# A change to a kernel

A Trainium2 kernel in raw Bass. Each change is traced through the code before it is run; then its result is given, and at the end why.

## The inputs

From the reference program:

~~~python
kernel_name = 'mk_conv_preact_d4_conv_nchw16_r2_52a106'
~~~

The reference program's inputs, by name, type and shape:

~~~text
x: float32 [8, 16, 64, 64]
L0_conv_W: float32 [4, 4, 48, 48, 3, 3]
L0_conv_b: float32 [4, 4, 48]
L1_conv_weight: float32 [16, 16, 3, 3]
L2_conv_base_weight: float32 [16, 16, 9, 9]
L2_conv_spline_weight: float32 [16, 16, 9, 9, 8]
L2_conv_spline_scaler: float32 [16, 16, 9, 9]
L2_conv_bias_weight: float32 [16]
L3_conv_combinator: float32 [16, 144]
L3_conv_bias: float32 [16]
~~~

## The kernel

This version passes the check below. Parts that the changes do not touch are left out, as marked.

~~~python
from contextlib import ExitStack
import numpy as np
import concourse.bass as bass
from concourse import mybir
P = 128
C = 16
WD = 64
HT = 64
PIX = 512
B = 8
K3 = 3
NG = 3
KC = K3 * C
TAPS = 9
TRIPLE = 3
HALO = 2 * C
YI = 8
YB = 8
BASES = 8
NJ = 2
FEATS = BASES + 1
CB_COLUMNS = 48
GROUP = 4
KAN_SETS = 2
ROUNDS = KAN_SETS * B
PAIRS = 5
RQ = 16
RX = 32
RW = RX + 1
TS = RQ * RW
EVEN = (RQ + 1) * RW
PATCH = EVEN + TS
HOFF = EVEN
SEG = 1 + EVEN + TS
LEAD = 1 + TS
HALF = B // 2
PIECE = 2 * SEG
SLOTS_K = 4
SLOTS_F = 3
SLOTS_S = 3
SLOTS_O = 4
STORE_LAG = 4
SLOTS_1 = 3
SSLOT = 2 * SEG + 1
TOP = 1 + EVEN
RIGHT, UP, DOWN = range(3)
GN_EPS = 1e-5
class Cell:
    def __init__(self, k, n_in, outs):
        self.k, self.n_in, self.outs = k, n_in, outs
        self.m = len(outs)
        self.kind = f"{n_in}{self.m}"
        self.pieces = 2 if self.kind == "33" else 1
        self.chunks = {3: 4, 2: 2, 1: 1}[self.m]
        self.rows = 6 * C if self.m == 3 else P
        self.in_rows = 4 * C if n_in == 1 else P
        self.stores = 0 if outs[0][1] is None else {3: 1, 2: 2, 1: 4}[self.m]
        self.halves = 2 if self.kind == "33" else 1
# ... lines 59 to 75 left out
ROW_AT = (0, EVEN, RW)
def shifted(seg, s, dx):
    x = s + dx - 1
    return seg[x % 2] + 1 + (x - x % 2) // 2
# ... lines 80 to 111 left out
COPIES = {"33": [(1, 2 * LEAD, 2 * LEAD, 2 * LEAD), (0, 2 * LEAD, 3 * LEAD, LEAD - 1),
# ... lines 113 to 117 left out
COLUMNS = {"33": 4 * LEAD, "13": 2 * SEG, "12": PATCH, "22": PATCH, "21": PATCH, "31": 2 * PATCH}
OWN_COLUMNS = {"33": 2 * LEAD, "31": PATCH}
W_AT = {5: 0, 9: 0, 6: 1056, 10: 1056, 1: 2112, 2: 2592, 13: 3072,
        4: 5760, 8: 5760, 7: 6784, 11: 6784, 0: 7808, 3: 7808, 14: 5760, 12: 8576, 15: 8576}
WA_SIZE = 8576 + 12 * P
W2_SIZE = 2 * (FEATS + PAIRS) * 2 * P
CLEARS = [(0, 1536), (1536, 3072), (3072, 4416), (4416, 5760), (5760, W2_SIZE)]
L3_AT = W2_SIZE
def build(nc, x, l0w, l0b, l1w, l2base, l2spline, l2scale, l2bias, l3w, l3bias, consts, out):
    F32, F32R = mybir.dt.float32, mybir.dt.float32r
    ALU, ACT = mybir.AluOpType, mybir.ActivationFunctionType
    cells = lattice()
    NC = len(cells)
    STEPS = NC * B
# ... lines 132 to 137 left out
    LAT = nc.dram_tensor("lattice", (n_rows, 2 * SEG), F32, kind="Internal").ap()
    LATS = LAT.rearrange("x (s f) -> (x s) f", s=2)
    TP = {}
    for cell in cells:
        columns = 288 if cell.m == 3 else 512
        if cell.kind == "31":
            TP[cell.k] = [nc.dram_tensor(f"taps{cell.k}{g}", (2, 2, n, C, 2, columns), F32, kind="Internal").ap()
                          for g, n in (("a", 2), ("b", 1))]
        else:
            shape = (2, 4, cell.n_in, C, columns) if cell.m == 3 else (2, 2, cell.n_in, C, 2, columns)
            TP[cell.k] = [nc.dram_tensor(f"taps{cell.k}", shape, F32, kind="Internal").ap()]
    TPK = nc.dram_tensor("taps_kan", (2, 2, KC, FEATS * 4 * C), F32, kind="Internal").ap()
# ... lines 150 to 155 left out
    TOTP, TOTCH = pieces_before[-1], chunks_before[-1]
# ... lines 157 to 161 left out
        user.update((q, s) for q in halves)
        halves_before.append(halves_before[s] + cell.halves)
        copied_before.append(copied_before[s] + (cell.pieces if COPIES[cell.kind] else 0))
    def piece_step(i):
        return max(s for s in range(STEPS) if pieces_before[s] <= i)
    def chunks_to(i):
        s = piece_step(i)
        return chunks_before[s] + cells[s // B].chunks * (i - pieces_before[s] + 1) // cells[s // B].pieces
    TURN_STEPS = {(k, 2): f"cell{k + 2}" for k in range(9)}
    TURN_STEPS.update({(9, 0): "cell11", (9, 3): "cell12", (10, 2): "cell13", (11, 2): "cell14", (12, 2): "cell15"})
    TURN_STEPS.update({(5, 5): "circular", (9, 6): "conv", (10, 5): "kan"})
    RAW_STEPS = {(k, 4): k + 3 for k in range(9)}
    RAW_STEPS.update({(8, 6): 12, (9, 4): 13, (10, 0): 14, (10, 6): 15})
    TURNS = ["cell0", "cell1"] + [TURN_STEPS[step] for step in sorted(TURN_STEPS)]
    TURN_AT = {name: n + 1 for n, name in enumerate(TURNS)}
# ... lines 177 to 183 left out
    EVENTS = []
# ... lines 185 to 188 left out
    EVENT_AT = {event: n + 2 for n, event in enumerate(EVENTS)}
    ctx = ExitStack()
    with ctx:
        def sb(name, shape, dt=F32):
            return ctx.enter_context(nc.sbuf_tensor(name, shape, dt))
        def sem(name):
            return ctx.enter_context(nc.semaphore(name))
        X = sb("X", [P, B, PIX])
        S = sb("S", [P, SLOTS_K * PIECE + SLOTS_S * SSLOT])
        F = sb("F", [P, SLOTS_F * 2 * PIECE], F32R)
        WA = sb("WA", [P, WA_SIZE], F32R)
        WX = sb("WX", [P, 8 * P + 1600], F32R)
        W3 = sb("W3", [P, 2, 4, P], F32R)
        KS = sb("KS", [P, 1782])
        RAW = [sb(f"RAW{i}", [NG * C, NG * C * 9]) for i in range(2)]
        RAW_ONE = [sb(f"RAW_ONE{i}", [C, C * 9]) for i in range(2)]
        KAN = sb("KAN", [P, FEATS * K3, KC])
        OT = sb("OT", [4 * C, 2, RQ, WD])
        G = sb("G", [P, P])
        CB = sb("CB", [P, CB_COLUMNS])
        IDF = sb("IDF", [NG * C, NG * C])
        BN_IN = sb("BN_IN", [NG * C, C])
        BN_REP = sb("BN_REP", [NG * C, YI, C])
        BIAS = sb("BIAS", [P, NC])
        OB_IN = sb("OB_IN", [2, C])
        OB_REP = sb("OB_REP", [2, YI, C])
        OB = sb("OB", [P, 2])
        STATS = sb("STATS", [P, B, 6])
        MV = sb("MV", [P, B, 2])
        GM = sb("GM", [P, B, 2])
        NV = sb("NV", [P, B])
        VE = sb("VE", [P, B])
        SIDE = CB[:, BASES + 3:BASES + 5]
        OWN = CB[:, BASES + 5 + YI:BASES + 5 + 2 * YI]
        REP = CB[:, BASES + 5 + 2 * YI:BASES + 5 + 2 * YI + C]
        TWOS = sb("TWOS", [P, 1])
        NHALF = sb("NHALF", [P, B])
        RS = sb("RS", [P, B])
        NBI = sb("NBI", [P, B])
        EDGE = sb("EDGE", [P, 4, BASES])
        EDGE_HI = sb("EDGE_HI", [P, BASES], F32R)
        EDGE_ROW = sb("EDGE_ROW", [P, PAIRS - 1, 2])
        W1 = WX[:, 0:8 * P].rearrange("p (a t m) -> p a t m", a=2, m=P)
        WT = WX[0:KC, 8 * P:8 * P + 1600].rearrange("p (a f) -> p a f", a=2)
        flat = S[:, :]
        ST = flat[:, SLOTS_K * PIECE:SLOTS_K * PIECE + SLOTS_S * SSLOT].rearrange("p (z f) -> p z f", z=SLOTS_S)
        XROW = flat[:, 0:HALF * RQ * WD].rearrange("p (i y w) -> p i y w", i=HALF, w=WD)
        XS = KS[:, 0:3 * TOP].rearrange("p (z f) -> p z f", z=3)
        FP = F[:, :].rearrange("p (s a f) -> p s a f", s=SLOTS_F, a=2)
        FZ = F[:, :].rearrange("p (s f) -> p s f", s=SLOTS_F)
        F1 = FZ[:, :, 2 * PATCH:2 * PATCH + 4 * TS].rearrange("p s (a f) -> p s a f", a=2)
        KAN_FLAT = KAN[:, :, :].rearrange("p q k -> p (q k)")
        NS1 = [KAN_FLAT[:, r * TS:(r + 1) * TS] for r in range(2)]
        NS = [KS[:, r * TS:(r + 1) * TS] for r in range(2)]
        SILU = KS[:, 2 * TS:3 * TS]
        NS3 = KAN_FLAT[:, 0:TS]
        FR = FZ[:, :, 0:4 * TS].rearrange("p s (t a f) -> p s t a f", t=2, a=2)
        FL = FZ[:, :, 2 * PATCH:2 * PATCH + 4 * TS].rearrange("p s (t a f) -> p s t a f", t=2, a=2)
        GROUP_TILES = (FR[:, 0:2], FL[:, 0:2])
        FS = WX[:, 0:4 * TS].rearrange("p (s a f) -> p s a f", s=2, a=2)
        AA = [flat[:, 4 * i * TS:(4 + 4 * i) * TS] for i in range(2)]
# ... lines 250 to 254 left out
        def wide(a):
            return a.rearrange("p (y w) -> p y w", w=RW)
        def pixels(a):
            return a.rearrange("p (y w) -> p y w", w=RX)
        def feature(t):
            return GROUP_TILES[t // GROUP][:, t % 2, t % GROUP // 2] if t < BASES else FR[:, 2, 0]
        def halo_pair(g):
            return FL[:, 2] if g == 0 else FS
        def halo_tile(t):
            return halo_pair(t // 2)[:, t % 2] if t < PAIRS - 1 else FR[:, 2, 1]
        def l3_slot(b):
            return L3S[max(0, b - B + 3)]
        PB = [ctx.enter_context(nc.psum_tensor(f"PB{i}", [P, 512], F32)) for i in range(8)]
        OUT_BANK = PB[0:2]
        SPLINE_BANK = (PB[5], PB[6], PB[0])
        RING_BANK = PB[3:7]
        LAST_BANK = PB[3:5]
        BIAS_BANK = PB[0]
        STAT_BANK = (PB[7], PB[2])
        TR_BANK = PB[7]
# ... lines 275 to 290 left out
        w2_clear = sem("w2_clear")
        wa_clear = sem("wa_clear")
        ns_clear = sem("ns_clear")
        ns3_clear = sem("ns3_clear")
# ... lines 295 to 299 left out
        w_loaded = [sem("w_loaded0"), sem("w_loaded1")]
        w1_loaded, w2_loaded, w3_loaded = sem("w1_loaded"), sem("w2_loaded"), sem("w3_loaded")
        mv_ready = sem("mv_ready")
        group_ready = sem("group_ready")
# ... lines 304 to 311 left out
        out_done = sem("out_done")
        evac_done = sem("evac_done")
        added = [sem(f"added{blk}") for blk in range(3)]
        turned = sem("turned")
# ... lines 316 to 328 left out
        edge_ready, edge_step, edge_done = sem("edge_ready"), sem("edge_step"), sem("edge_done")
# ... lines 330 to 335 left out
        def dma_total(dmas):
            return 16 * len(list(dmas))
        def raw_slot(s):
            first = halves_before[s] % SLOTS_K * PIECE
            return flat[:, first:first + cells[s // B].halves * PIECE]
        def raw_view(s, h):
            cell, raw = cells[s // B], raw_slot(s)
            if cell.kind == "33":
                return raw.rearrange("p (t f) -> p t f", t=4)[:, :, h * HOFF:h * HOFF + LEAD]
            return raw[0:cell.in_rows, 0:COLUMNS[cell.kind]]
        def piece_view(s, h, part):
            cell, slot = cells[s // B], (pieces_before[s] + h) % SLOTS_F
            first = part * (PATCH if cell.kind == "21" else PIECE)
            to = FZ[0:cell.in_rows, slot, first:first + COLUMNS[cell.kind]]
            return to.rearrange("p (t f) -> p t f", t=4) if cell.kind == "33" else to
        def staged(s):
            return ST[:, s % SLOTS_S]
        def target_row(p, b, o, r):
            m = 1 if p is None else cells[p].m
            return first_row[p] + b * m * HALO + (r * m + o if m < 3 else 2 * o + r) * C
        def source_row(k, g, b, r):
            p, o = source_of[k, g]
            return target_row(p, b, o, r)
# ... lines 359 to 371 left out
        def patch_loads(even_rows, odd_rows, k, g, b):
            even, odd = (LATS[2 * first:2 * first + HALO] for first in (source_row(k, g, b, r) for r in range(2)))
            yield even_rows, even[:, 0:PATCH]
            yield odd_rows[:, 0:EVEN], odd[:, TS:PATCH]
            yield odd_rows[:, EVEN:PATCH], odd[:, 0:TS]
        def input_loads(s):
            k, b = divmod(s, B)
            cell, raw = cells[k], raw_slot(s)
            for g in range(cell.n_in):
                t, n = g // 2, min(cell.n_in, 2) if g < 2 else 1
                if cell.m == 3:
                    yield from row_loads(raw[g % 2 * 4 * C:(g % 2 + 1) * 4 * C, t * PIECE:(t + 1) * PIECE], k, g, b)
                else:
                    even, odd = (raw[(r * n + g % 2) * HALO:(r * n + g % 2 + 1) * HALO, t * PATCH:(t + 1) * PATCH]
                                 for r in range(2))
                    yield from patch_loads(even, odd, k, g, b)
# ... lines 388 to 400 left out
        def image_store(p, b, st):
            first = target_row(p, b, 0, 0)
            dst = LAT[first:first + HALO]
            for s in range(2):
                for h in range(2):
                    rows = s * 4 * C + h * HALO
                    if h == 0:
                        yield dst[:, s * SEG:s * SEG + EVEN + s], st[rows:rows + HALO, 1 - s:TOP]
                    else:
                        yield dst[:, s * SEG + EVEN + s:(s + 1) * SEG], st[rows:rows + HALO, 1:2 + TS - s]
# ... lines 411 to 414 left out
        def taps_shape(name):
            if name == "kan":
                return KC, 720, 0, FEATS, 80, C, KC
            if name in ("circular", "conv"):
                return C, 720, 1, K3, 144, KC, KC
            cell = cells[int(name[4:])]
            if cell.m == 3:
                return cell.n_in * C, 720, 0, 9, 80, C, KC
            if cell.m == 2:
                return cell.n_in * C, 800, 1, K3, 160, HALO, 3 * HALO
            return cell.n_in * C, 720, 1, K3, 144, KC, KC
        def taps_view(name, part):
            rows, size, skip, n, step, first, run = taps_shape(name)
            every = WT[0:rows, part, 0:size].rearrange("p (n f) -> p n f", f=step)
            return every[:, skip:skip + n, first:first + run]
        def turned_view(name):
            rows, _, _, n, _, _, run = taps_shape(name)
            return TR_BANK[0:rows, 0:n * run].rearrange("p (n f) -> p n f", f=run)
# ... lines 433 to 460 left out
        def cell_spread(cell):
            def to(rows, at, n, t=None):
                dst = WA[rows, W_AT[cell.k] + at:W_AT[cell.k] + at + n].bitcast(F32)
                return dst if t is None else dst.rearrange("p (t f) -> p t f", t=t)
# ... lines 465 to 489 left out
            else:
# ... lines 491 to 494 left out
                if cell.n_in == 3:
                    hi, lo = (TP[cell.k][1][part].rearrange("r g c s (u f) -> (r g c s) u f", u=4) for part in range(2))
                    for dy in range(3):
# ... lines 498 to 501 left out
                        yield to(high, (18 + dy) * P, P, 2), lo[:, 2:4, cols]
        def single_spread(to):
            for part in range(2):
                src = WT[0:C, part, 0:720].bitcast(F32).rearrange("p (x f) -> p x f", x=5)
                for s in range(2):
                    blocks = [(s * 4 * C + y * C, 0, 4 - y) for y in range(4)]
                    blocks += [(side * HALO + s * C, 2, (5, 0)[side]) for side in range(2)]
                    for row, tile, first in blocks:
                        dst = to[row:row + C, part, tile:tile + 2, :].bitcast(F32)
                        yield (dst.rearrange("p d (s f) -> p (d s) f", s=2),
                               src[:, s:s + 4, first * C:(first + 4) * C])
        def own_tile(part, t, dx):
            return ((part * FEATS + t) * 2 + dx) * P
        def halo_weights(part, t, dx):
            return 4 * FEATS * P + ((part * PAIRS + t) * 2 + dx) * P
        def order_at(t):
            return t // 2 + (0 if t % 2 == 0 else PAIRS)
        def kan_spread(what):
            def blocks(first, n):
                return W2[:, first:first + n * 4 * 4 * C].bitcast(F32).rearrange("p (u f) -> p u f", f=4 * C)
# ... lines 522 to 538 left out
        def share(n, b, parts):
            b = min(max(b, 0), parts)
            return n * b // parts
# ... lines 542 to 548 left out
        def started(b):
            return 0 if b == 0 else 3 + 5 * (b - 1)
        def used(b, what):
            if what in ("halo0", "halo1"):
                return started(b + 1) + (2, 3)[what == "halo1"] - (1 if b == B - 1 else 0)
            return started(b) + (1 if what == "group0" else (2, 3)[what == "group1"] + (2 if b else 0))
        def group_halos(g):
            for odd in range(2):
                own = GROUP_TILES[g][:, odd].rearrange("p t a f -> p (t a) f")
                halo = halo_pair(g)[odd * 4 * C:(odd + 1) * 4 * C].rearrange("p t a f -> p (t a) f")
                yield from image_halos(own, halo, False)
# ... lines 560 to 572 left out
        def pool_stores(b):
            return 16 * sum(4 if i < B - 3 else 2 for i in range(b % 2, b + 1, 2))
        def sync_stores(b):
            return 16 * sum(0 if i < B - 3 else 2 for i in range(b % 2, b + 1, 2))
        def out_dmas(b):
            for y in range(4):
                yield out[b].rearrange("c (q r) w -> r c q w", r=4)[y], OT[y * C:(y + 1) * C, b % 2]
        @block.sync
        def _(sp):
# ... lines 582 to 586 left out
            def load_taps(k):
                sp.dma_start(RAW[k % 2][:, :], l0w[k // 4, k % 4].rearrange("o i k d -> o (i k d)"))\
                  .then_inc(raw_loaded[k % 2], 16)
# ... lines 590 to 593 left out
            def l1_halos(j):
                z = j % SLOTS_1
                sp.wait_ge(l1_lo, j + 1)
                for dst, src in image_halos(F1[:, z, :, 0:TS], F1[:, z, :, TS:2 * TS], True):
                    sp.dma_start(dst, src).then_inc(l1_halo[z], 16)
            def store_outputs(s):
                if s // B < NC - 1:
                    sp.wait_ge(evac_done, chunks_before[s + 1])
                    for dst, src in output_stores(s):
                        sp.dma_start(dst, src).then_inc(image_stored[s % B], 16)
# ... lines 604 to 625 left out
            def l3_halos(b):
                slot = l3_slot(b)
                sp.wait_ge(l3_lo, b + 1)
                for dst, src in image_halos(slot[:, 0], slot[:, 1], False):
                    sp.dma_start(dst, src).then_inc(l3_halo[max(0, b - B + 3)], 16)
# ... lines 631 to 657 left out
        def _(pool):
# ... lines 659 to 666 left out
            def norm(par, images, n):
                pool.wait_ge(nv_ready, n)
                pool.tensor_tensor(RS[:, images], VE[:, par], NHALF[:, par], ALU.pow).then_inc(pool_norm, 1)
                pool.wait_ge(pool_norm, n)
                pool.tensor_tensor(NBI[:, images], GM[:, par, 0], RS[:, images], ALU.mult).then_inc(norm_ready, 1)
            def norm_event(blk, b):
                n = EVENT_AT[blk, b]
                norm(slice(n % B, n % B + 1), slice(b, b + 1), n)
            def clear_taps(name):
                n = TURN_AT[name]
                before = TURNS[n - 2]
                if before in ("circular", "conv"):
                    loaded, to = (w1_loaded, W1) if before == "circular" else (w3_loaded, W3)
                    pool.wait_ge(loaded, dma_total(single_spread(to)))
                pool.wait_ge(tp_stored, tp_after[before])
                pool.memset(WT[:, :, :].bitcast(F32), 0.0).then_inc(wt_clear, 1)
            def store_taps(name):
                pool.wait_ge(turned_hi, TURN_AT[name])
                pool.wait_ge(turned_lo, TURN_AT[name])
                for dst, src in tap_stores(name):
                    pool.dma_start(dst, src).then_inc(tp_stored, 16)
            def spread_cell(k, b, parts):
                if b == 0:
                    pool.wait_ge(tp_stored, tp_after[f"cell{k}"])
                dmas = list(cell_spread(cells[k]))
                for dst, src in dmas[share(len(dmas), b, parts):share(len(dmas), b + 1, parts)]:
                    pool.dma_start(dst, src).then_inc(w_loaded[k % 2], 16)
            def spread_single(name, b):
                to, loaded = (W1, w1_loaded) if name == "circular" else (W3, w3_loaded)
                if b == 0:
                    pool.wait_ge(turned_hi, TURN_AT[name])
                    pool.wait_ge(turned_lo, TURN_AT[name])
                dmas = list(single_spread(to))
                for dst, src in dmas[share(len(dmas), b, 3):share(len(dmas), b + 1, 3)]:
                    pool.dma_start(dst, src).then_inc(loaded, 16)
# ... lines 702 to 707 left out
            SPL = kan_flat[:, o0:o1].rearrange("o (j a n s) -> o j a n s", j=NJ, a=9, n=9)
            SPF = kan_flat[:, o0:o1].rearrange("o (q s) -> o q s", s=BASES)
            SCL = kan_flat[:, o1:o2]
            BAS = kan_flat[:, o2:o3]
            BAV = BAS.rearrange("o (j a n) -> o j a n", j=NJ, a=9)
            SUM = SPF.rearrange("o (j a n) s -> o j a (n s)", j=NJ, a=9)
            TWO = kan_flat[:, o3:o3 + FEATS * 9 * NJ].rearrange("o (q j) -> o q j", j=NJ)
            def load_kan(groups):
                for g in groups:
                    js, rows = slice(g * NJ, (g + 1) * NJ), slice(C * g, C * (g + 1))
                    pool.dma_start(kan_flat[rows, o0:o1],
                                   l2spline[:, js].rearrange("o j a n s -> o (j a n s)")).then_inc(kan_loaded, 16)
                    pool.dma_start(SCL[rows], l2scale[:, js].rearrange("o j a n -> o (j a n)"))\
                        .then_inc(kan_loaded, 16)
                    pool.dma_start(BAS[rows], l2base[:, js].rearrange("o j a n -> o (j a n)")).then_inc(kan_loaded, 16)
            def kan_scale():
                pool.wait_ge(kan_loaded, 3 * 16 * (C // NJ))
                scl = SCL.rearrange("o (q s) -> o q s", s=1).broadcast_to([P, NJ * 81, BASES])
                pool.tensor_tensor(SPF, SPF, scl, ALU.mult).then_inc(pool_step, 1)
            def kan_sum(rows):
                for a in rows:
                    pool.wait_ge(pool_step, 2 * a - 1)
                    pool.tensor_tensor(SUM[:, :, 0], SUM[:, :, 0], SUM[:, :, a], ALU.add).then_inc(pool_step, 1)
                    pool.tensor_tensor(BAV[:, :, 0], BAV[:, :, 0], BAV[:, :, a], ALU.add).then_inc(pool_step, 1)
            def kan_order():
                pool.wait_ge(pool_step, 17)
                n = BASES * 9
                for j in range(NJ):
                    dst = TWO[:, 0:n, j].rearrange("o (s d k) -> o s d k", s=BASES, d=K3)
                    src = SPL[:, j, 0].rearrange("o (k d) s -> o s d k", d=K3)
                    pool.tensor_scalar(dst, src, 1.0 / 6.0, None, ALU.mult)
                    dst = TWO[:, n:n + 9, j].rearrange("o (d k) -> o d k", d=K3)
                    last = pool.tensor_scalar(dst, BAV[:, j, 0].rearrange("o (k d) -> o d k", d=K3), 0.5, None,
                                              ALU.mult)
                last.then_inc(pool_step, 1)
            def kan_mask(groups):
                pool.wait_ge(pool_step, 18)
                kan = KAN[:, :, :].rearrange("o q (k c) -> o (q k) c", c=C)
                for g in groups:
                    last = pool.tensor_scalar(kan[:, :, g * NJ:(g + 1) * NJ], TWO, OWN[:, g:g + 1], None, ALU.mult)
                last.then_inc(kan_ready, 1)
            def clear_w2(n):
                first, last = CLEARS[n]
                pool.memset(W2[:, first:last].bitcast(F32), 0.0).then_inc(w2_clear, 1)
            def spread_kan(what, b, parts):
                if b == 0:
                    pool.wait_ge(tp_stored, tp_after["kan"])
                    pool.wait_ge(w2_clear, (3, 4, 5)[what])
                dmas = list(kan_spread(what))
                for dst, src in dmas[share(len(dmas), b, parts):share(len(dmas), b + 1, parts)]:
                    pool.dma_start(dst, src).then_inc(w2_loaded, 16)
# ... lines 759 to 767 left out
            for s in range(STEPS):
# ... lines 769 to 819 left out
                if k < NC - 1:
                    pool.wait_ge(evac_done, chunks_before[s + 1])
                else:
                    if b >= 1:
# ... lines 824 to 828 left out
            norm_event(1, 3)
            pool.wait_ge(out_done, TOTCH)
            pool.memset(L3S[0][:, 1].bitcast(F32), 0.0).then_inc(l3_clear, 1)
            pool.memset(FR[:, 2, 1].bitcast(F32), 0.0)
            norm_event(1, 4)
            def edge_rows(g):
                for side in range(2):
                    row = halo_pair(g).rearrange("p t a f -> p (t a) f")[:, :, side * (RQ - 1) * RW:][:, :, 0:RW]
                    value = EDGE_ROW[:, 2 * g:2 * g + 2].rearrange("p t (a f) -> p (t a) f", f=1)
                    pool.tensor_copy(row, value.broadcast_to([P, 4, RW])).then_inc(edge_step, 1)
                    pool.wait_ge(edge_step, 2 * g + side + 1)
# ... lines 840 to 844 left out
            pool.wait_ge(tp_stored, tp_after[TURNS[-1]])
            pool.wait_ge(w3_loaded, dma_total(single_spread(W3)))
            edge_rows(1)
            pool.memset(NS3, 0.0).then_inc(edge_done, 1)
# ... lines 849 to 851 left out
            def out_part(b, dmas):
                pool.wait_ge(out_staged, b + 1)
                for dst, src in dmas:
                    pool.dma_start(dst, src).then_inc(stored_pool[b % 2], 16)
# ... lines 856 to 872 left out
        def _(act):
# ... lines 874 to 881 left out
            def turned_hi_part(name):
                n = TURN_AT[name]
                act.wait_ge(wt_clear, n)
                act.wait_ge(turned, n)
                act.activation(taps_view(name, 0), turned_view(name), ACT.Copy).then_inc(turned_hi, 1)
            def normalise(dst, src, b, rows=slice(0, P)):
                return act.activation(dst, src, ACT.Identity, bias=NBI[rows, b:b + 1], scale=RS[rows, b:b + 1])
            def skewed(dst, b):
                for s in range(2):
                    rows = slice(s * 4 * C, (s + 1) * 4 * C)
                    last = normalise(wide(dst)[rows, :, s:s + RX], pixels(X[rows, b]), b, rows)
                return last
            def split_hi(s, h):
                i = pieces_before[s] + h
                if h == 0:
                    act.wait_ge(image_loaded[halves_before[s] % SLOTS_K], loads_after[s])
                if i >= SLOTS_F:
                    act.wait_ge(out_done, chunks_to(i - SLOTS_F))
                act.activation(piece_view(s, h, 0), raw_view(s, h), ACT.Copy).then_inc(hi_ready, 1)
            def evacuate(s, chunks):
                k, b = divmod(s, B)
                cell = cells[k]
                to = staged(s)[0:cell.rows]
                for c in chunks:
                    n = chunks_before[s] + c
                    at = 1 + (c // 2 * HOFF + c % 2 * (SEG + 1) if cell.m == 3 else c * HOFF)
                    act.wait_ge(out_done, n + 1)
                    act.activation(wide(to[:, at:at + TS])[:, :, 0:RX], pixels(RING_BANK[n % SLOTS_O][0:cell.rows, :]),
                                   ACT.Relu, bias=BIAS[0:cell.rows, k:k + 1]).then_inc(evac_done, 1)
            def l1_rows(j):
                ns, z = NS1[j % 2], j % SLOTS_1
# ... lines 913 to 962 left out
            def kan_image(b):
                act.wait_ge(norm_ready, EVENT_AT[1, b])
                if b >= 2:
                    act.wait_ge(silu_ready, b - 1)
                skewed(NS[b % 2], b).then_inc(k_ns, 1)
                act.wait_ge(k_ns, b + 1)
# ... lines 969 to 987 left out
            def feature_hi(n):
                b, g = divmod(n, KAN_SETS)
                act.wait_ge(feat_ready, n + 1)
                if b:
                    act.wait_ge(tile_used, used(b - 1, f"group{g}"))
                    act.wait_ge(halo_rows[g], b * 8 * 16)
                elif g == 0:
                    act.wait_ge(out_done, TOTCH)
                else:
                    act.wait_ge(l1_done, B)
                act.activation(GROUP_TILES[g][:, :, :, 0], U2[n % 2].rearrange("p (o t f) -> p o t f", o=2, t=2),
                               ACT.Relu).then_inc(feat_hi, 1)
            def l3_rows(b):
                act.wait_ge(norm_ready, EVENT_AT[2, b])
                if b:
                    act.wait_ge(l3_lo, b)
                skewed(NS3, b).then_inc(l3_ns, 1)
                act.wait_ge(l3_ns, b + 1)
                if 0 < b <= B - 3:
                    act.wait_ge(l3_done, b)
                act.activation(l3_slot(b)[:, 0, 0], NS3, ACT.Copy).then_inc(l3_hi, 1)
            act.wait_ge(ns_clear, 1)
            act.wait_ge(lo_ready, TOTP)
            kan_image(0)
            hats(0)
            l1_rows(B - 1)
            for n in range(ROUNDS):
                b, g = divmod(n, KAN_SETS)
                if n:
                    feature_hi(n - 1)
                if g == 0:
                    if b:
                        act.wait_ge(silu_lo, b)
                    act.activation(SILU, NS[b % 2], ACT.Tanh, scale=0.5).then_inc(tanh_ready, 1)
                else:
                    act.wait_ge(silu_ready, b + 1)
                    if b:
                        act.wait_ge(tile_used, used(b - 1, "silu"))
                        act.wait_ge(halo_rows[KAN_SETS], b * 64)
                    act.activation(FR[:, 2, 0, 0], SILU, ACT.Copy).then_inc(silu_hi, 1)
                    if b + 1 < B:
                        kan_image(b + 1)
                if n + 1 < ROUNDS:
                    hats(n + 1)
                if g == 0 and b == 3:
                    act.wait_ge(edge_done, 2)
                if g == 0 and b >= 3:
                    l3_rows(b - 3)
            feature_hi(ROUNDS - 1)
            for b in range(B - 3, B):
                if b == B - 2:
                    act.wait_ge(l3_clear, 2)
                l3_rows(b)
        @block.vector
        def _(dve):
            steps = iter(range(1, 10000))
            nc.vector.memset(WT[:, :, :].bitcast(F32), 0.0).then_inc(wt_clear, 1)
            nc.vector.memset(XS[:, :, :], 0.0)
            gaps = flat[:, 2 * PIECE:4 * PIECE].rearrange("p (t f) -> p t f", t=4)
            nc.vector.memset(gaps[:, :, LEAD:HOFF], 0.0)
            for first in (960, 2016, 2496, 2976):
                nc.vector.memset(WA[4 * C:P, first:first + 96].bitcast(F32), 0.0)
            nc.vector.memset(W1[4 * C:P, :, 2:4].bitcast(F32), 0.0)
            nc.vector.memset(W3[4 * C:P, :, 2:4].bitcast(F32), 0.0).then_inc(wa_clear, 1)
            nc.vector.memset(ST[:, :, :], 0.0).then_inc(st_clear, 1)
            def turned_lo_part(name):
                dve.wait_ge(turned_hi, TURN_AT[name])
                nc.vector.tensor_tensor(taps_view(name, 1), turned_view(name), taps_view(name, 0).bitcast(F32),
                                        ALU.subtract).then_inc(turned_lo, 1)
            dve.wait_ge(const_loaded, 6 * 16)
            for yi in range(YI):
                nc.vector.tensor_copy(BN_REP[:, yi], BN_IN[:, :])
                last = nc.vector.tensor_copy(OB_REP[:, yi], OB_IN[:, :])
            last.then_inc(bias_rep, 1)
            turned_lo_part("cell0")
            for i in range(HALF):
                dve.wait_ge(x_loaded[i], 4 * 16)
                dve.wait_ge(x_loaded_pool[i], 4 * 16)
                for s in range(2):
                    last = nc.vector.tensor_copy(X[s * 4 * C:(s + 1) * 4 * C, 2 * i].rearrange("p (y w) -> p y w", w=RX),
                                                 XROW[0:4 * C, i].rearrange("p y (w s) -> p s y w", s=2)[:, s])
                last.then_inc(x_split, 1)
            turned_lo_part("cell1")
            for b in range(B):
                if b % 2:
                    dve.wait_ge(x_split_act, b // 2 + 1)
                else:
                    dve.wait_ge(x_split, b // 2 + 1)
                last = nc.vector.bn_stats(STATS[:, b], X[:, b])
            last.then_inc(dve_step, 1)
            dve.wait_ge(dve_step, next(steps))
            for b in range(B):
                last = nc.vector.bn_aggr(MV[:, b], STATS[:, b])
            last.then_inc(dve_step, 1)
            dve.wait_ge(dve_step, next(steps))
            def squares(cols):
                m, v = MV[:, cols, 0], MV[:, cols, 1]
                nc.vector.tensor_tensor(NV[:, cols], m, m, ALU.mult).then_inc(dve_step, 1)
                dve.wait_ge(dve_step, next(steps))
                nc.vector.scalar_tensor_tensor(v, v, GN_EPS, NV[:, cols], ALU.add, ALU.add).then_inc(mv_ready, 1)
            def group_stats(cols, n):
                dve.wait_ge(group_ready, n)
                g = GM[:, cols, :].rearrange("p b a -> p (b a)")
                nc.vector.tensor_scalar(g, STAT_BANK[n % 2][:, 2 * cols.start:2 * cols.stop], -1.0, None, ALU.mult)\
                    .then_inc(dve_step, 1)
                dve.wait_ge(dve_step, next(steps))
                m, v = GM[:, cols, 0], GM[:, cols, 1]
                nc.vector.tensor_tensor(NV[:, cols], m, m, ALU.mult).then_inc(dve_step, 1)
                dve.wait_ge(dve_step, next(steps))
                nc.vector.scalar_tensor_tensor(VE[:, cols], NV[:, cols], -1.0, v, ALU.mult, ALU.subtract)\
                    .then_inc(nv_ready, 1)
            def image_stats(blk, b):
                par = EVENT_AT[blk, b] % B
                nc.vector.bn_stats(STATS[:, par], X[:, b]).then_inc(dve_step, 1)
                dve.wait_ge(dve_step, next(steps))
                nc.vector.bn_aggr(MV[:, par], STATS[:, par]).then_inc(dve_step, 1)
                dve.wait_ge(dve_step, next(steps))
                squares(slice(par, par + 1))
            def tail(blk, b):
                n = EVENT_AT[blk, b]
                if n > B:
                    dve.wait_ge(norm_ready, n - B)
                group_stats(slice(n % B, n % B + 1), n)
# ... lines 1111 to 1176 left out
            def l1_split_lo(j):
                dve.wait_ge(l1_hi, j + 1)
                z = j % SLOTS_1
                nc.vector.tensor_tensor(F1[:, z, 1, 0:TS], NS1[j % 2], F1[:, z, 0, 0:TS].bitcast(F32), ALU.subtract)\
                    .then_inc(l1_lo, 1)
            def l1_update(j):
                dve.wait_ge(l1_done, j + 1)
                nc.vector.tensor_tensor(X[:, j], OUT_BANK[j % 2][:, :], X[:, j], ALU.add).then_inc(added[1], 1)
                dve.wait_ge(added[1], j + 1)
                image_stats(1, j)
            split_lo(0)
            split_lo(1)
            for s in range(STEPS):
# ... lines 1190 to 1194 left out
                if k == NC - 1:
                    dve.wait_ge(evac_done, chunks_before[s + 1])
                    nc.vector.tensor_tensor(pixels(X[:, b]), pixels(X[:, b]),
                                            wide(staged(s)[:, 1:1 + TS])[:, :, 0:RX], ALU.add).then_inc(added[0], 1)
# ... lines 1199 to 1208 left out
            def update(b):
                dve.wait_ge(tile_used, used(b, "halo1"))
                nc.vector.scalar_tensor_tensor(X[:, b], SPLINE_BANK[b % 3][:, :], OB[:, 0:1], X[:, b], ALU.add, ALU.add)\
                    .then_inc(added[2], 1)
                dve.wait_ge(added[2], b + 1)
                image_stats(2, b)
            def l3_split_lo(b):
                dve.wait_ge(l3_hi, b + 1)
                slot = l3_slot(b)
                nc.vector.tensor_tensor(slot[:, 0, 1], NS3, slot[:, 0, 0].bitcast(F32), ALU.subtract).then_inc(l3_lo, 1)
            def last_update(b):
                dve.wait_ge(l3_done, b + 1)
                if b >= 2:
                    dve.wait_ge(stored_pool[b % 2], pool_stores(b - 2))
                if b - 2 >= B - 3:
                    dve.wait_ge(stored[b % 2], sync_stores(b - 2))
                for s in range(2):
                    rows = slice(s * 4 * C, (s + 1) * 4 * C)
                    last = nc.vector.scalar_tensor_tensor(
                        OT[:, b % 2].rearrange("p y (w s) -> p s y w", s=2)[:, s],
                        pixels(LAST_BANK[b % 2][rows, :]), OB[rows, 1:2], pixels(X[rows, b]), ALU.add, ALU.add)
                last.then_inc(out_staged, 1)
            def feature_lo(n):
                g = n % KAN_SETS
                dve.wait_ge(feat_hi, n + 1)
                to = GROUP_TILES[g]
                full = U2[n % 2].rearrange("p (o t f) -> p o t f", o=2, t=2)
                for odd in range(2):
                    last = nc.vector.scalar_tensor_tensor(to[:, odd, :, 1], full[:, odd], 0.0,
                                                          to[:, odd, :, 0].bitcast(F32), ALU.max, ALU.subtract)
                last.then_inc(feat_lo, 1)
            def inner(n):
                dve.wait_ge(kan_a2, n + 1)
                nc.vector.scalar_tensor_tensor(A2[n % 2], AA[n % 2], 2.0, A2[n % 2], ALU.subtract, ALU.mult)\
                    .then_inc(near, 1)
            def outer(n):
                dve.wait_ge(kan_v2, n + 1)
                nc.vector.scalar_tensor_tensor(U2[n % 2], AA[n % 2], 2.0, U2[n % 2], ALU.subtract, ALU.mult,
                                               reverse0=True).then_inc(far, 1)
            def basis(n):
                dve.wait_ge(near, n + 1)
                dve.wait_ge(far, n + 1)
                nc.vector.scalar_tensor_tensor(U2[n % 2], A2[n % 2], 4.0, U2[n % 2], ALU.add, ALU.min)\
                    .then_inc(feat_ready, 1)
            def silu(b):
                dve.wait_ge(tanh_ready, b + 1)
                nc.vector.scalar_tensor_tensor(SILU, SILU, 1.0, NS[b % 2], ALU.add, ALU.mult).then_inc(silu_ready, 1)
            def silu_low(b):
                dve.wait_ge(silu_hi, b + 1)
                nc.vector.tensor_tensor(FR[:, 2, 0, 1], SILU, FR[:, 2, 0, 0].bitcast(F32), ALU.subtract)\
                    .then_inc(silu_lo, 1)
# ... lines 1260 to 1307 left out
            last_update(B - 1)
        @block.tensor
        def _(pe):
            pe.wait_ge(const_loaded, 6 * 16)
            pe.wait_ge(wa_clear, 1)
            def group_means(blk, b):
                n = EVENT_AT[blk, b]
                par = n % B
                pe.wait_ge(nv_ready, max(1, n - 2))
                pe.wait_ge(turned_lo, len(TURNS))
                pe.wait_ge(mv_ready, n)
                nc.tensor.matmul(STAT_BANK[n % 2][:, 2 * par:2 * par + 2], G[:, :], MV[:, par, :],
                                 start=True, stop=True).then_inc(group_ready, 1)
            def turn(name):
                n = TURN_AT[name]
                if n > 1:
                    pe.wait_ge(turned_lo, n - 1)
                view = turned_view(name)
                if name == "kan":
                    pe.wait_ge(kan_ready, 2)
                    for t in range(FEATS):
                        for dx in range(K3):
                            last = nc.tensor.matmul(view[:, order_at(t), (2 - dx) * C:(3 - dx) * C],
                                                    KAN[:, t * K3 + dx, :], REP, start=True, stop=True)
                elif name in ("circular", "conv"):
                    pe.wait_ge(single_loaded, 32)
                    raw = RAW_ONE[0][:, :].rearrange("o (c t) -> o t c", t=TAPS) if name == "circular" \
                        else RAW_ONE[1][:, :].rearrange("o (t c) -> o t c", t=TAPS)
                    for q in range(TAPS):
                        ky, kx = divmod(q, K3)
                        tap = TAPS - 1 - q if name == "circular" else q
                        last = nc.tensor.matmul(view[:, 2 - kx, (2 - ky) * C:(3 - ky) * C], raw[:, tap, :],
                                                IDF[0:C, 0:C], start=True, stop=True)
                else:
                    k = int(name[4:])
                    cell = cells[k]
                    pe.wait_ge(raw_loaded[k % 2], 16 * (k // 2 + 1))
                    raw = RAW[k % 2][:, :].rearrange("o (i t) -> o t i", t=TAPS)
                    groups = [g for g, _, _ in cell.outs]
                    step = groups[1] - groups[0] if cell.m > 1 else 1
                    pick = IDF[:, :].rearrange("o (g c) -> o g c", c=C)[:, groups[0]:groups[-1] + 1:step]
                    for q in range(TAPS):
                        ky, kx = divmod(q, K3)
                        if cell.m == 3:
                            to = view.rearrange("p (x o) f -> p x o f", o=3)[:, kx, :, (2 - ky) * C:(3 - ky) * C]
                        elif cell.m == 2:
                            to = view[:, 2 - kx, (2 - ky) * HALO:(3 - ky) * HALO]
                        else:
                            to = view[:, 2 - kx, (2 - ky) * C:(3 - ky) * C]
                        last = nc.tensor.matmul(to, raw[:, q, 0:cell.n_in * C], pick, start=True, stop=True)
                last.then_inc(turned, 1)
            PRODUCTS = ((0, 0), (0, 1), (1, 0))
            def products(bank, todo, open_, close):
                todo = [(weights[wp], moving[fp]) for weights, moving in todo for wp, fp in PRODUCTS]
                for n, (weights, moving) in enumerate(todo):
                    last = nc.tensor.matmul(pixels(bank[:, :]), weights, moving,
                                            start=open_ and n == 0, stop=close and n == len(todo) - 1)
                return last
            def at_shift(tile, rows, dx):
                return [wide(tile[0:rows, part])[:, :, dx:dx + RX] for part in range(2)]
            def cell_step(s):
                k, b = divmod(s, B)
                cell = cells[k]
                if b == 0:
                    pe.wait_ge(w_loaded[k % 2], w_after[k])
                per_piece = cell.chunks // cell.pieces
                for p in range(cell.pieces):
                    i = pieces_before[s] + p
                    pe.wait_ge(hi_ready, i + 1)
                    pe.wait_ge(lo_ready, i + 1)
                    for c in range(per_piece):
                        n = chunks_before[s] + p * per_piece + c
                        if n >= SLOTS_O:
                            pe.wait_ge(evac_done, n - SLOTS_O + 1)
                        bank = pixels(RING_BANK[n % SLOTS_O][0:cell.rows, :])
                        h, parity = (c, 0) if cell.m < 3 else divmod(c, 2)
                        todo = terms(cell.kind, h, parity)
                        for j, (part, at, rows, tile) in enumerate(todo):
                            first = W_AT[k] + tile
                            base = part * (PATCH if cell.kind == "21" else PIECE) + at
                            last = nc.tensor.matmul(bank, WA[0:rows, first:first + cell.rows],
                                                    wide(FZ[0:rows, i % SLOTS_F, base:base + TS])[:, :, 0:RX],
                                                    start=j == 0, stop=j == len(todo) - 1)
                        last.then_inc(out_done, 1)
            def single_step(bank, weights, own, halo):
                todo = [((weights[:, 0, 1 - dx], weights[:, 1, 1 - dx]), at_shift(own, P, dx)) for dx in range(2)]
                products(bank, todo, True, False)
                todo = [((weights[:, 0, 3 - dx], weights[:, 1, 3 - dx]), at_shift(halo, P, dx))
                        for dx in range(2)]
                return products(bank, todo, False, True)
            def l1_step(j):
                z = j % SLOTS_1
                pe.wait_ge(l1_lo, j + 1)
                pe.wait_ge(l1_halo[z], 8 * 16 * (j // SLOTS_1 + 1))
                if j >= 2:
                    pe.wait_ge(added[1], j - 1)
                single_step(OUT_BANK[j % 2], W1, F1[:, z, :, 0:TS], F1[:, z, :, TS:2 * TS]).then_inc(l1_done, 1)
            turn("cell0")
            pe.wait_ge(bias_rep, 1)
            nc.tensor.matmul(BIAS_BANK[:, 0:NG * C], BN_REP[:, :, :].rearrange("k y c -> k (y c)"), IDF[:, :],
                             start=True, stop=True)
            nc.tensor.matmul(BIAS_BANK[:, 64:66], OB_REP[:, :, :].rearrange("k y c -> k (y c)"), IDF[0:2, 0:2],
                             start=True, stop=True).then_inc(bias_done, 1)
            turn("cell1")
            pe.wait_ge(mv_ready, 1)
            nc.tensor.matmul(STAT_BANK[1][:, 0:2 * B], G[:, :], MV[:, :, :].rearrange("p b a -> p (b a)"),
                             start=True, stop=True).then_inc(group_ready, 1)
            for s in range(STEPS):
                k, b = divmod(s, B)
                cell_step(s)
                if (k, b) in TURN_STEPS:
                    turn(TURN_STEPS[k, b])
                if k == NC - 1:
                    if b == 0:
                        pe.wait_ge(w1_loaded, dma_total(single_spread(W1)))
                        pe.wait_ge(bias_ready, 1)
                    if b >= 1:
                        group_means(0, b - 1)
                    if b >= 4:
                        l1_step(b - 4)
                    if b >= 6:
                        group_means(1, b - 6)
            group_means(0, B - 1)
            l1_step(B - 4)
            group_means(1, 2)
            l1_step(B - 3)
            group_means(1, 3)
            l1_step(B - 2)
            group_means(1, 4)
            l1_step(B - 1)
            pe.wait_ge(w2_loaded, W2_DMAS)
            pe.wait_ge(w3_loaded, dma_total(single_spread(W3)))
            def own_weights(t, dx):
                return [W2[:, own_tile(part, order_at(t), 1 - dx):][:, 0:P] for part in range(2)]
            def halo_step(bank, t, close):
                todo = [([W2[:, halo_weights(part, t, 1 - dx):][:, 0:P] for part in range(2)],
                         at_shift(halo_tile(t), P, dx)) for dx in range(2)]
                return products(bank, todo, False, close)
            def l3_step(b):
                z = max(0, b - B + 3)
                pe.wait_ge(l3_lo, b + 1)
                pe.wait_ge(l3_halo[z], 4 * 16 * (b + 1 if z == 0 else 1))
                if b >= 2:
                    pe.wait_ge(out_staged, b - 1)
                single_step(LAST_BANK[b % 2], W3, l3_slot(b)[:, 0], l3_slot(b)[:, 1]).then_inc(l3_done, 1)
            def halo_steps(b, g):
                bank = SPLINE_BANK[b % 3]
                if g == 1:
                    pe.wait_ge(halo_rows[KAN_SETS], (b + 1) * 64)
                    halo_step(bank, PAIRS - 1, False)
                pe.wait_ge(halo_rows[g], (b + 1) * 8 * 16)
                halo_step(bank, 2 * g, False)
                halo_step(bank, 2 * g + 1, g == 1).then_inc(tile_used, 1)
            pe.wait_ge(evac_done, TOTCH)
            for b in range(B):
                bank = SPLINE_BANK[b % 3]
                if b >= 2:
                    group_means(2, b - 2)
                if b == 2:
                    pe.wait_ge(added[1], B - 1)
                if b >= 3:
                    pe.wait_ge(added[2], b - 2)
                for g in range(KAN_SETS):
                    pe.wait_ge(feat_hi, KAN_SETS * b + g + 1)
                    pe.wait_ge(feat_lo, KAN_SETS * b + g + 1)
                    todo = [(own_weights(t, dx), at_shift(feature(t), P, dx))
                            for t in range(GROUP * g, GROUP * (g + 1)) for dx in range(2)]
                    products(bank, todo, g == 0, False).then_inc(tile_used, 1)
                    if g == 0:
                        if b < 2:
                            group_means(1, (5, 7)[b])
                        if b == 1:
                            pe.wait_ge(edge_done, 2)
                        if b:
                            halo_steps(b - 1, 0)
                            halo_steps(b - 1, 1)
                        pe.wait_ge(silu_hi, b + 1)
                        pe.wait_ge(silu_lo, b + 1)
                        todo = [(own_weights(BASES, dx), at_shift(feature(BASES), P, dx)) for dx in range(2)]
                        products(bank, todo, False, False).then_inc(tile_used, 1)
                        if b >= 3:
                            l3_step(b - 3)
                if b == 0:
                    group_means(1, 6)
            group_means(2, B - 2)
            halo_steps(B - 1, 0)
            halo_steps(B - 1, 1)
            l3_step(B - 3)
            group_means(2, B - 1)
            l3_step(B - 2)
            l3_step(B - 1)
_INS = ["x", "L0_conv_W", "L0_conv_b", "L1_conv_weight", "L2_conv_base_weight", "L2_conv_spline_weight",
        "L2_conv_spline_scaler", "L2_conv_bias_weight", "L3_conv_combinator", "L3_conv_bias"]
def shape_constants():
    n_sel = TRIPLE * P + NG * 3 * HALO
    c = np.zeros((P, P + NG * C + CB_COLUMNS + n_sel), np.float32)
    ch = np.arange(P) % C
    c[:, 0:P] = (ch[:, None] // 2 == ch[None, :] // 2) / 16.0
    c[0:NG * C, P:P + NG * C] = np.eye(NG * C)
    at = P + NG * C
    for i in range(BASES):
        c[:, at + i] = 3.5 - i
    for t in range(3):
        c[:, at + BASES + t] = 3.5 - (3 * t + np.arange(P) // HALO)
    for side in range(2):
        c[:, at + BASES + 3 + side] = np.arange(P) // C % 2 == side
    for j in range(YI):
        c[:, at + BASES + 5 + j] = np.abs(np.arange(P) // C - j) <= 1
    for g in range(C // NJ):
        c[:, at + BASES + 5 + YI + g] = np.arange(P) // C == g
    for o in range(C):
        c[:, at + BASES + 5 + 2 * YI + o] = ch == o
    at += CB_COLUMNS
    ky, k_c = np.arange(KC) // C, np.arange(KC) % C
    for j in range(YI):
        s = at + j % TRIPLE * P
        c[0:KC, s:s + P] += (np.arange(P) // C == j + ky[:, None] - 1) & (ch == k_c[:, None])
    rows = np.arange(3 * HALO)
    for g in range(NG):
        s = at + TRIPLE * P + g * 3 * HALO
        c[0:KC, s:s + 3 * HALO] = ((rows // HALO == g) & (ky[:, None] == 2 * (rows // C % 2))
                                   & (rows % C == k_c[:, None]))
    return c
def kernel(**inputs):
    import concourse.bacc as bacc
    from concourse.bass_utils import run_bass_kernel_spmd
    nc = bacc.Bacc("TRN2", target_bir_lowering=False, num_devices=1)
    arrays, args = {}, []
    for name in _INS:
        a = np.ascontiguousarray(inputs[name])
        arrays[f"in_{name}"] = a
        args.append(nc.dram_tensor(f"in_{name}", a.shape, mybir.dt.from_np(a.dtype), kind="ExternalInput").ap())
    consts = shape_constants()
    arrays["in_consts"] = consts
    args.append(nc.dram_tensor("in_consts", consts.shape, mybir.dt.float32, kind="ExternalInput").ap())
    out = nc.dram_tensor("out_0", (B, C, YI * YB, WD), mybir.dt.float32, kind="ExternalOutput").ap()
# ... lines 1544 to 1547 left out
~~~

## The check

Each version is built for the chip and then run in the instruction-level simulator with its race detector on. The run must end, and the outputs must be finite and agree with the reference within bounds. A version can fail by a data race, a semaphore race, a deadlock, NaN or inf, wrong values, a read of memory that it has not written, or a refusal by the build. The simulator fills memory that was never written with NaN and refuses most reads of bytes that still belong to an earlier tile. The race detector takes semaphore waits and drains, with what follows from them, as order. Queue order serves between TensorE's matmuls and transposes, except in the row-tile case below; on another engine it does not order a compute instruction's write after an earlier compute instruction's read, whatever the distance. It also counts as data races, when nothing orders them, two engines on one PSUM bank and 32-partition quadrant, reads included; two matmuls from different row tiles of one tiling mode into one bank and quadrant; and two Pool instructions in which different Q7 cores both read or both write the same 16 partitions, the cores being counted from each operand's start partition. A wait on an engine's compute instruction covers its earlier compute instructions. Most reads of SBUF or PSUM bytes last written under another tensor's name are refused, padding included.

## Change 1, to the kernel above

~~~diff
--- before.py
+++ after.py
@@ -1048,7 +1048,7 @@
             for first in (960, 2016, 2496, 2976):
                 nc.vector.memset(WA[4 * C:P, first:first + 96].bitcast(F32), 0.0)
             nc.vector.memset(W1[4 * C:P, :, 2:4].bitcast(F32), 0.0)
-            nc.vector.memset(W3[4 * C:P, :, 2:4].bitcast(F32), 0.0).then_inc(wa_clear, 1)
+            nc.vector.memset(W3[:, :, :, :].bitcast(F32), 0.0).then_inc(wa_clear, 1)
             nc.vector.memset(ST[:, :, :], 0.0).then_inc(st_clear, 1)
             def turned_lo_part(name):
                 dve.wait_ge(turned_hi, TURN_AT[name])
@@ -1402,6 +1402,12 @@
                 if j >= 2:
                     pe.wait_ge(added[1], j - 1)
                 single_step(OUT_BANK[j % 2], W1, F1[:, z, :, 0:TS], F1[:, z, :, TS:2 * TS]).then_inc(l1_done, 1)
+            def keep_warm(operand, n, rows, step, width):
+                flat_in = operand.rearrange("p a t m -> p (a t m)")[:, 0:rows * step]
+                for i in range(n):
+                    nc.tensor.matmul(PB[3][:, 0:rows * width].rearrange("p (y w) -> p y w", w=width),
+                                     operand[:, 0, 0], flat_in.rearrange("p (y w) -> p y w", w=step)[:, :, 0:width],
+                                     start=True, stop=True)
             turn("cell0")
             pe.wait_ge(bias_rep, 1)
             nc.tensor.matmul(BIAS_BANK[:, 0:NG * C], BN_REP[:, :, :].rearrange("k y c -> k (y c)"), IDF[:, :],
@@ -1412,6 +1418,8 @@
             pe.wait_ge(mv_ready, 1)
             nc.tensor.matmul(STAT_BANK[1][:, 0:2 * B], G[:, :], MV[:, :, :].rearrange("p b a -> p (b a)"),
                              start=True, stop=True).then_inc(group_ready, 1)
+            for rows, step, width in ((1, 512, 512), (8, 65, 64), (16, 33, 32), (16, 32, 32)):
+                keep_warm(W3, 18, rows, step, width)
             for s in range(STEPS):
                 k, b = divmod(s, B)
                 cell_step(s)
@@ -1430,11 +1438,16 @@
             group_means(0, B - 1)
             l1_step(B - 4)
             group_means(1, 2)
+            pe.wait_ge(evac_done, TOTCH)
+            pe.wait_ge(w3_loaded, dma_total(single_spread(W3)))
+            keep_warm(W3, 12, 1, 512, 512)
             l1_step(B - 3)
             group_means(1, 3)
             l1_step(B - 2)
             group_means(1, 4)
+            keep_warm(W3, 28, 1, 512, 512)
             l1_step(B - 1)
+            keep_warm(W3, 16, 1, 512, 512)
             pe.wait_ge(w2_loaded, W2_DMAS)
             pe.wait_ge(w3_loaded, dma_total(single_spread(W3)))
             def own_weights(t, dx):
@@ -1485,10 +1498,13 @@
                         pe.wait_ge(silu_lo, b + 1)
                         todo = [(own_weights(BASES, dx), at_shift(feature(BASES), P, dx)) for dx in range(2)]
                         products(bank, todo, False, False).then_inc(tile_used, 1)
+                        if b == 0:
+                            keep_warm(W3, 6, 1, 512, 512)
                         if b >= 3:
                             l3_step(b - 3)
                 if b == 0:
                     group_means(1, 6)
+                    keep_warm(W3, 24, 1, 512, 512)
             group_means(2, B - 2)
             halo_steps(B - 1, 0)
             halo_steps(B - 1, 1)
~~~

### Trace

1. The hunks in order.
 - The vector memset of `W3[4 * C:P, :, 2:4]` becomes a memset of all of `W3`, still incrementing `wa_clear`.
 - `keep_warm` is new: fp32r matmuls reading `W3`, writing `PB[3]`, with no increment.
 - Before the step loop: four calls of 18 matmuls.
 - After `group_means(1, 2)`: waits on `evac_done` (TOTCH) and `w3_loaded`, then 12 matmuls.
 - 28 matmuls after `group_means(1, 4)`, and 16 after `l1_step(B - 1)`.
 - In the KAN loop at b = 0: 6 after the silu products, 24 after `group_means(1, 6)`.

2. Shapes. `W3` is `[P, 2, 4, P]`, so `(a t m)` gives 1024 columns per partition. The four cases take 1×512 = 512, 8×65 = 520, 16×33 = 528 and 16×32 = 512 columns, all within 1024. Outputs are 1×512, 8×64, 16×32 and 16×32, each 512 fp32 elements, or 2048 bytes: exactly one bank, which the Trainium skill gives as the limit of one matmul output. The stationary `operand[:, 0, 0]` is `[128, 128]`. Moving views have shape `[128, y, width]`, equal to the output views. Both operands are F32R in SBUF and the output is fp32 in PSUM. The 33/32 form is what `wide(...)[:, :, 0:RX]` already gives the array.

3. Is `operand.rearrange` legal, given that `W3` is the object returned by `sb`, not a slice? Elsewhere the kernel slices first, as in `KAN[:, :, :].rearrange`. Slicing the object itself is used in `weights[:, 0, 1 - dx]` with `W3`. Printed lines do not define the object's methods, and the Trainium skill does not say. No printed line refuses it; a residual doubt stays.

4. Does every byte read by the first 72 matmuls have a writer? They read partitions 0 to 127, tiles `a = 0`, columns up to 527, which spills into `a = 1` (512 to 527). The old memset covered only partitions 64 to 127 of tiles 2:4; the new one covers all 1024 columns of all partitions. PE begins with `pe.wait_ge(wa_clear, 1)`, and the increment now sits on exactly this memset. The values are 0.0, so the products are 0 and no NaN arises.

5. Can the larger memset overwrite loaded weights? The DMAs into `W3` come from `spread_single("conv", b)`, whose first part waits on `turned_hi` and `turned_lo` at `TURN_AT["conv"]`. Those increments need the vector queue to run `turned_lo_part`, issued after the memset; a wait on an engine's compute instruction covers its earlier compute instructions. So the DMAs land after the memset. Do they still fill what is needed? For s = 0, 1 the four y blocks write rows s·64 + y·16, tiles 0:2, covering 128 rows. The side blocks write rows 0, 32, 16, 48, tiles 2:4, covering rows 0 to 63. Rows 64 to 127 of tiles 2:4 stay zero, as before. Values of `W3` after loading are the same as before.

6. Are the early reads of `W3` ordered before those DMA writes? The DMAs wait on `turned_hi` for conv; ACT produces it after `act.wait_ge(turned, n)`; PE increments `turned` on the conv turn matmuls at step (9, 6), issued after all 72 warm matmuls. The Trainium skill says matmuls start and complete in program order. So the write after read is closed by `turned`.

7. `PB[3]` before the loop. `RING_BANK = PB[3:7]`, so chunk 0 uses `PB[3]`. Earlier users on PE are `TR_BANK` (PB[7]), `BIAS_BANK` (PB[0]) and `STAT_BANK[1]` (PB[2]), none of them PB[3]. Chunk n = 0 has no `evac_done` wait because n < 4, and follows the warm matmuls on the same queue with `start=j == 0`, overwriting. ACT reads PB[3] only after `out_done` 1, which covers the warm matmuls. Row tiles: the warm matmul uses all 128 rows, and the cell matmuls' operands start at partition 0 too; these are not two different row tiles of one mode.

8. `PB[3]` after the loop. Does an evacuation still read it? The added `pe.wait_ge(evac_done, TOTCH)` covers every ACT read of the ring, chunk by chunk to the last. All `out_done` chunks are issued by then.

9. Can that earlier wait deadlock, with ACT's last evacuation depending on `l1_step(5)` or later? `group_means(0, B - 1)` sits before it and waits on `mv_ready` at event (0, 7). In the printed part, the last cell's vector code waits on `evac_done` at `chunks_before[s + 1]`, then increments `added[0]`; image statistics of X for image 7 need that addition. At s = 127 the value is TOTCH. The call that starts those statistics is among unseen lines, yet statistics of the final X[7] can only follow its `added[0]`. So PE already passed a point requiring TOTCH, and the new wait adds no new dependence.

10. A `w3_loaded` wait is added earlier; the old one stays. `clear_taps` for the turn after conv, cell13 at (10, 2), has `before == "conv"` and waits for the full `dma_total(single_spread(W3))`. Its `wt_clear` gates `turned_hi` for cell13, then `turned_lo`. PE turns at (10, 5) and later wait on `turned_lo`, so PE cannot leave the loop unless the total has been reached. No cycle. The total counts all increments, so no partial count can meet it. The same wait orders the 12 matmuls' reads after the DMA writes.

11. Calls between `l1_step` calls. `l1_step` uses `OUT_BANK` PB[0] and PB[1]; `group_means` uses PB[7] and PB[2]. Who else touches PB[3] here? ACT has finished evacuating; `LAST_BANK` starts with `l3_step(0)`, issued at b = 3. The 28 and 16 matmuls thus have PB[3] alone. `hats` and `l1_rows` are partly unseen, but named PSUM aliases show no ACT user of PB[3] besides the ring.

12. KAN loop, b = 0. The 6 matmuls follow the silu products in `SPLINE_BANK[0]` = PB[5], whose accumulation is still open. Does `start=True` clear it? The Trainium skill limits that clearing to the bank containing the output, here PB[3]. Accumulation in PB[5] keeps its bits. The 24 after `group_means(1, 6)` are alike. At b = 3, `l3_step(0)` opens PB[3] with start on its first product; the vector engine reads it after `l3_done`. A middle trip, b = 4, writes PB[4] in `l3_step(1)`; no warm matmul runs there. The last, `l3_step(7)`, is also untouched.

13. Semaphore counts: `keep_warm` increments nothing, so `tile_used`, `l1_done` and `out_done` keep their counts. `wa_clear` still rises once.

14. Weighing. The riskiest access is the group of 12 writes to `PB[3]` after the loop, closed by `pe.wait_ge(evac_done, TOTCH)`; the early `W3` reads are closed by the full memset under `wa_clear`. Discarded warm results are overwritten before any read. What remains is the direct `rearrange` on the tensor object and unseen lines. The forecast is a pass.

Verdict before the run: it passes the check (chance of passing: 88 in 100).

### Result

The version passed the check. It also gave the right result on a Trainium2 chip.

## Why change 1 passed

A near version failed with a data race:

~~~text
RaceCondition: Single-core race (core 0)
WRITE(WX) without proper synchronization with prior op READ(WX) which is PE instruction #4221, but this WRITE is only synchronized with PE instructions through #4205.
Prior Instruction I-11248 :  PE Matmult out=[dt.float32@PB3_set:[[512, 128], [1, 512]]] in=[dt.float32r@WX_set:[[2624, 128], [1, 512]], dt.float32r@WX_set:[[2624, 128], [1, 128]]] start_tensor_calc=True stop_tensor_calc=True tile_size=(128, 128) tile_position=(0, 0) 
Current Instruction I-2916 :  PL TensorCopy wait:S[w3_loaded]>=384 out=[dt.float32r@WX_set:[[2624, 128], [528, 4], [1, 33]]] in=[dt.float32@EDGE_ROW_set+4:[[8, 128], [1, 4], [0, 33]]]  update:S[edge_step]++1
~~~

From that version to this one:

~~~diff
--- before.py
+++ after.py
@@ -1440,12 +1440,13 @@
             group_means(1, 2)
             pe.wait_ge(evac_done, TOTCH)
-            keep_warm(W1, 12, 1, 512, 512)
+            pe.wait_ge(w3_loaded, dma_total(single_spread(W3)))
+            keep_warm(W3, 12, 1, 512, 512)
             l1_step(B - 3)
             group_means(1, 3)
             l1_step(B - 2)
             group_means(1, 4)
-            keep_warm(W1, 28, 1, 512, 512)
+            keep_warm(W3, 28, 1, 512, 512)
             l1_step(B - 1)
-            keep_warm(W1, 16, 1, 512, 512)
+            keep_warm(W3, 16, 1, 512, 512)
             pe.wait_ge(w2_loaded, W2_DMAS)
             pe.wait_ge(w3_loaded, dma_total(single_spread(W3)))
@@ -1499,5 +1500,5 @@
                         products(bank, todo, False, False).then_inc(tile_used, 1)
                         if b == 0:
-                            keep_warm(W1, 6, 1, 512, 512)
+                            keep_warm(W3, 6, 1, 512, 512)
                         if b >= 3:
                             l3_step(b - 3)
~~~

It could most easily have broken at the operand of the late warm matmuls. They increment nothing, so a later write to their operand has only other instructions' semaphores to order it. `keep_warm(W3, ...)` keeps it right: `W3` is its own tensor, and the printed code writes it only by the opening memset and the `single_spread(W3)` DMAs. The added `w3_loaded` wait, 24 DMAs × 16 = 384, puts those DMAs before the late reads.

The near version read `W1`, which is `WX[:, 0:8 * P]`. `FS = WX[:, 0:4 * TS]` shares those bytes, and Pool's `edge_rows(1)` writes them. The message shows that `tensor_copy`: four runs of 33 at step 528 (TS), with input `EDGE_ROW+4`. It overlaps the matmul's columns 0 to 511 at 0 to 32. Pool was ordered only through PE #4205, and the racing read is #4221. The gap of 16 fits the 16 matmuls after `l1_step(B - 1)`, so that pair is likely. The waits between `edge_rows(0)` and `edge_rows(1)` are partly left out. The six W1 matmuls in the KAN loop come later still; a race on them alone was not run.

The rule comes from the message and code: a read by another engine, such as these PE matmuls, that no wait covers does not protect its bytes from Pool.

The trace in hindsight. The deciding steps are 10, which orders the `W3` loads before the late reads, and 8, which orders the `PB[3]` writes. Step 4 is false in one number, "columns up to 527": the 33-step view ends at 15×33+31 = 526, and only the slice reaches 527. No step asked whether anything writes `W3` after its loads, which is the risk the near version exposes for `W1`; the printed code shows no such writer. Step 3's doubt over `operand.rearrange` is settled, since the build accepted it. Steps 9 and 11 leaned on left-out lines, the statistics call in 9 and `hats` and `l1_rows` in 11; the pass shows no deadlock and no race there.

To carry over. When filler matmuls that increment nothing are added, check every later writer of their operand's bytes, under every alias of that tensor, for a wait that covers the last filler.
